# A change to a kernel

A Trainium2 kernel in raw Bass. Each change is traced through the code before it is run; then its result is given, and at the end why.

## The inputs

The reference program's inputs, by name, type and shape:

~~~text
x: float32 [1, 1024, 128]
ctx_1024: float32 [1, 6404, 128]
g_xattn: float32 [1]
g_ffn: float32 [1]
L0_xattn_Wq: float32 [128, 128]
L0_xattn_Wkv: float32 [16, 128]
L0_xattn_Wc: float32 [128, 128]
L0_ffn_rW1: float32 [128, 512]
L0_ffn_rb1: float32 [512]
L0_ffn_rW2: float32 [512, 512]
L0_ffn_rb2: float32 [512]
L0_ffn_rW3: float32 [512, 8]
L0_ffn_rb3: float32 [8]
L0_ffn_eW1: float32 [8, 128, 512]
L0_ffn_eb1: float32 [8, 512]
L0_ffn_eW2: float32 [8, 512, 128]
L0_ffn_eb2: float32 [8, 128]
~~~

## The kernel

This version passes the check below. Parts that the changes do not touch are left out, as marked.

~~~python
from contextlib import ExitStack
import concourse.bass as bass
from concourse import mybir
F32 = mybir.dt.float32
F32R = mybir.dt.float32r
U32 = mybir.dt.uint32
ALU = mybir.AluOpType
ACT = mybir.ActivationFunctionType
AX = mybir.AxisListType
P = 128
D = 128
TOK = 1024
NT = TOK // P
# ... lines 14 to 18 left out
HALF = 512
NL = TOK // HALF
SCALE = 1.0 / (DH ** 0.5)
EPS = 1e-5
HID = 4 * D
KH = HID // P
E, TOPK = 8, 2
CAP = int(TOK / E * 1.25)
SLOTS = E * CAP
NS = SLOTS // P
NG, GH = 4, 4
RS = 32
W = 256
# ... lines 32 to 37 left out
CHUNK = max(e - b for b, e in CHUNKS)
NKG = -(-PAIRS // HALF)
LOWEST = -3.0e38
# ... lines 41 to 48 stand in the diff
    outf = out.rearrange("a l d -> (a l) d")
    with ExitStack() as stack:
        def sb(name, shape, dt=F32):
            return stack.enter_context(nc.sbuf_tensor(name, shape, dt))
        def sem(name):
            return stack.enter_context(nc.semaphore(name))
        ps = stack.enter_context(nc.psum_tensor("ps", [P, 8 * HALF], F32))
        def bank(b, n=1):
            return ps[:, b * HALF:(b + n) * HALF]
        ident = sb("ident", [P, P])
        ones = sb("ones", [P, P])
        below = sb("below", [P, P])
        x_sb = sb("x_sb", [P, NT, D])
# ... lines 62 to 68 stand in the diff
        stats = sb("stats", [P, NT, 6])
        mv = sb("mv", [P, NT, 2])
        var_eps = sb("var_eps", [P, NT])
# ... lines 72 to 74 left out
        iota8_i = sb("iota8_i", [P, E], mybir.dt.int32)
        rw1_sb = sb("rw1_sb", [P, HID])
        rw2_sb = sb("rw2_sb", [P, KH, HID])
# ... lines 78 to 85 stand in the diff
        kv_nat = sba("kv_nat", [P, NKV, 2, D])
        shared = sba("shared", [P, 4 * PAIRS], F32R)
        kvt_hi = (shared[:, 0:PAIRS], shared[:, PAIRS:2 * PAIRS])
        kvt_lo = (shared[:, 2 * PAIRS:3 * PAIRS], shared[:, 3 * PAIRS:4 * PAIRS])
# ... lines 90 to 96 stand in the diff
        q_rows = sba("q_rows", [P, NG, TOK], F32R)
        with ExitStack() as early:
            gain = early.enter_context(nc.sbuf_tensor("gain", [P, 3, CHUNK], F32))
            q_nat = early.enter_context(nc.sbuf_tensor("q_nat", [P, NT, D], F32))
            q_a = early.enter_context(nc.sbuf_tensor("q_a", [P, HALF], F32R))
        k_blk = sba("k_blk", [P, GH, TOK], F32R)
# ... lines 103 to 120 left out
        seen_f = sba("seen_f", [P, NT + 1])
        n_rows = sba("n_rows", [1, 1], mybir.dt.int32)
        slot = sba("slot", [P, NT])
# ... lines 124 to 132 stand in the diff
        row_f = sba("row_f", [P, NT])
        row_u = sba("row_u", [P, NT], U32)
        uses = sba("uses", [P, NT])
# ... lines 136 to 153 left out
        mem = kv_flat[:, 16 * W:16 * W + TOK].rearrange("p (t d) -> p t d", t=NT)
        memT = kv_flat[:, 16 * W + TOK:16 * W + 2 * TOK]
        rden = sba("rden", [P, H])
# ... lines 157 to 189 stand in the diff
        s_small = sem("small_loaded"); s_wql = sem("wq_loaded"); s_w = sem("weights_loaded")
        s_const = sem("pool_consts"); s_zero = sem("zero_written")
        s_cT = sem("consts_transposed"); s_cs = sem("consts_copied")
        s_ve = sem("variance_ready"); s_rstd = sem("rstd_ready"); s_xn = sem("xn_ready")
        s_xT = sem("xn_transposed"); s_xTs = sem("xnT_copied"); s_qp = sem("q_projected")
        s_qhi = sem("q_hi_ready"); s_qlo = sem("q_lo_ready")
        s_kvT = sem("kv_transposed"); s_khi = sem("kvt_hi_ready"); s_klo = sem("kvt_lo_ready")
        s_sc = sem("scores_ready"); s_scd = sem("score_gains_product"); s_rl = sem("gains_ready"); s_qn = sem("q_nat_ready"); s_pair = [sem("pair0_gathered"), sem("pair1_gathered")]; s_kd = sem("pairs_differenced"); s_qnp = sem("q_nat_product"); s_dots = sem("pair_products_ready"); s_odd = sem("odd_ready"); s_kz = sem("key_blocks_zeroed"); s_scu = sem("scores_used"); s_idx = sem("idx_ready")
        s_diag = sem("diag_ready"); s_row = sem("id_row_product"); s_rowc = sem("id_row_copied")
        s_q4 = sem("q_rows_product"); s_qa = sem("q_rows_rounded"); s_q4u = sem("q_rows_ready")
        s_first = sem("first_ready"); s_slot = sem("slots_product"); s_pk = sem("picks_ready")
        s_rows = sem("rows_product"); s_count = sem("row_count_ready"); s_idxc = sem("row_list_ready")
        s_mem = [sem(f"mem_gathered{j}") for j in range(4)]
        s_mT = sem("mem_transposed"); s_mTs = sem("memT_copied"); s_mkv = sem("mkv_product")
        s_ka = sem("keys_rounded"); s_kb = sem("mkv_ready")
        s_p1 = sem("logits_for_max_ready"); s_p1u = sem("logits_for_max_used")
        s_nmrow = [sem(f"minus_max_row{L}") for L in range(NQ)]
        s_lg = sem("logits_ready"); s_ex = sem("probs_ready"); s_avd = sem("av_done"); s_avc = sem("av_copied")
        s_avT = sem("av_transposed"); s_att = sem("att_ready"); s_attT = sem("att_transposed"); s_attTs = sem("attT_copied")
        s_wc = sem("projected"); s_x1 = sem("x1_ready")
# ... lines 210 to 223 stand in the diff
        def max_jobs(T):
            units = H // (2 if T <= 4 else 1)
            jobs = []
# ... lines 227 to 252 left out
        def _(sp):
# ... lines 254 to 260 left out
            sp.dma_start(rw1_sb[:], rW1).then_inc(s_w, 16)
            sp.dma_start(rw2_sb[:], rW2.rearrange("(k p) n -> p k n", p=P)).then_inc(s_w, 16)
            sp.dma_start(rw3_sb[:], rW3.rearrange("(k p) n -> p k n", p=P)).then_inc(s_w, 16)
            sp.dma_start(ew1_sb[:], eW1.rearrange("e c h -> c e h")).then_inc(s_w, 16)
            sp.dma_start(ew2_sb[:], eW2.rearrange("e (k p) c -> p e k c", p=P)).then_inc(s_w, 16)
            def minus_max_rows(T):
                for q, done in enumerate(max_turns(T)):
                    sp.wait_ge(s_p1u, done)
                    cols = slice(q * W, (q + 1) * W)
                    for r, src in ((3 * DH, nm_hi), (3 * DH + 1, nm_lo)):
# ... lines 271 to 285 stand in the diff
            def link(ins):
                n[0] += 1
                ins.then_inc(s_pool, 1)
                pool.wait_ge(s_pool, n[0])
            link(pool.memset(ident[:], 0.0))
            pool.affine_select(out=ident[:], in_=ident[:], compare_op=ALU.not_equal, fill=1.0, base=0,
                               pattern=[[-1, P]], channel_multiplier=1).then_inc(s_const, 1)
            link(pool.memset(ones[:], 1.0))
            pool.affine_select(out=below[:], in_=ones[:], compare_op=ALU.is_gt, fill=0.0, base=0,
                               pattern=[[1, P]], channel_multiplier=-1).then_inc(s_const, 1)
            link(pool.memset(minus_half[:], -0.5))
            for j in range(6):
                pool.wait_ge(s_kv[j], 16)
                r, tiles = (P, slice(j * KV_PIECE, (j + 1) * KV_PIECE)) if j < 5 else (TAIL, slice(NKV - 1, NKV))
                pool.tensor_tensor(kv_nat[0:r, tiles, 1, :], kv_nat[0:r, tiles, 1, :], kv_nat[0:r, tiles, 0, :],
                                   ALU.subtract).then_inc(s_kd, 1)
# ... lines 302 to 304 left out
            link(pool.iota(iota8_i[:], pattern=[[1, E]], base=0, channel_multiplier=0))
            pool.tensor_copy(iota8[:], iota8_i[:]).then_inc(s_const, 1)
            link(pool.memset(not_earlier[:], 0.0))
            link(pool.affine_select(out=not_earlier[:], in_=not_earlier[:], compare_op=ALU.is_gt, fill=-FAR,
# ... lines 309 to 315 stand in the diff
                link(pool.tensor_scalar(ge[:, j:j + 1], rr[:], float(RS), -float(RS), ALU.is_ge, ALU.mult))
                link(pool.tensor_tensor(rr[:], rr[:], ge[:, j:j + 1], ALU.add))
            for k, r in enumerate((DH, 2 * DH, 3 * DH, 3 * DH + 2)):
                link(pool.tensor_scalar(ge[:, 4 + k:5 + k], rr[:], float(r), None, ALU.is_ge))
            link(pool.tensor_tensor(q_low[:], ge[:, 4:5], ge[:, 5:6], ALU.subtract))
            link(pool.tensor_tensor(k_low[:], ge[:, 5:6], ge[:, 6:7], ALU.subtract))
            link(pool.tensor_tensor(k_one[:], ge[:, 6:7], ge[:, 7:8], ALU.subtract))
            link(pool.tensor_scalar(q_sgn[:], q_low[:], -2.0, 1.0, ALU.mult, ALU.add))
            link(pool.tensor_scalar(k_sgn[:], k_low[:], -2.0, 1.0, ALU.mult, ALU.add))
            link(pool.memset(wq_rep[:], 0.0))
            pool.memset(wk_rep[:], 0.0).then_inc(s_const, 1)
            link(pool.memset(first[:], 0.0))
# ... lines 328 to 335 stand in the diff
                pool.indirect_dma_start(out=pair[:, b2, :], out_offset=None, in_=kv_pairs,
                                        in_offset=bass.IndirectOffsetOnAxis(ap=at8[:, b2, 0:1], axis=0)
                                        ).then_inc(s_pair[b2], 16)
                pool.wait_ge(s_pair[b2], 16 * (i // 2 + 1))
                link(pool.tensor_tensor(pair[:, b2, D:], pair[:, b2, D:], pair[:, b2, 0:D], ALU.subtract))
                pool.wait_ge(s_qn, NL)
                pool.tensor_tensor(pair[:, b2, 0:D], pair[:, b2, D:], q_nat[:, i, :], ALU.mult).then_inc(s_dots, 1)
# ... lines 343 to 346 left out
            def gather(T):
                pool.wait_ge(s_idxc, 1)
                for t in range(T):
                    if t >= 4:
                        pool.wait_ge(s_mT, t - 3)
                    pool.indirect_dma_start(out=mem[:, t, :], out_offset=None, in_=kv,
                                            in_offset=bass.IndirectOffsetOnAxis(ap=row_u[:, t:t + 1], axis=0)
                                            ).then_inc(s_mem[t % 4], 16)
# ... lines 355 to 373 stand in the diff
            act.dma_start(wkv_nat[:], Wkv).then_inc(s_small, 16)
# ... lines 375 to 385 stand in the diff
                act.wait_ge(s_xT, n + 1)
                act.copy(xnT[:, n * HALF:(n + 1) * HALF], bank(6 + n)).then_inc(s_xTs, 1)
            for n in range(NL):
                act.wait_ge(s_qp, n + 1)
                act.copy(q_hi[:, n * HALF:(n + 1) * HALF], bank(6 + n)).then_inc(s_qhi, 1)
            for n in range(NL):
                act.wait_ge(s_qnp, n + 1)
                act.copy(q_nat[:, 4 * n:4 * n + 4, :], bank(6 + n).rearrange("p (t e) -> p t e", t=4)).then_inc(s_qn, 1)
            def round_kv(jobs):
                for k in jobs:
                    g, part = divmod(k, 2)
# ... lines 397 to 432 left out
            def attention_act(T):
                for t in range(T + 1):
# ... lines 435 to 437 left out
                    if t:
# ... lines 439 to 442 left out
                        act.activation(k_a[:, (t - 1) % 2, :], ps[:, b * HALF:b * HALF + P], ACT.Identity,
                                       scale=k_sgn[:, 0:1], bias=k_one[:, 0:1]).then_inc(s_ka, 1)
# ... lines 445 to 451 left out
                for period in range(1, NQ + 2):
                    for s in range(steps):
# ... lines 454 to 456 left out
                        if period <= NQ:
# ... lines 458 to 460 left out
                            for b in range(GH // HB):
                                act.wait_ge(s_lg, n + 1)
                                act.activation(probs[:, u % 2, b * HB:(b + 1) * HB, :], bank(4 + n % 2), ACT.Exp,
                                               scale=SCALE).then_inc(s_ex, 1)
# ... lines 465 to 467 left out
                            copy_av(u // T - 1)
            by_count(act, attention_act)
# ... lines 470 to 475 stand in the diff
                    act.wait_ge(s_h1, n + 1)
                    act.activation(h1[:, k, L * HALF:(L + 1) * HALF], bank(n % 4), ACT.Relu,
                                   bias=consts[:, C_B + E * KH + k:C_B + E * KH + k + 1]).then_inc(s_h1s, 1)
                    n += 1
            n = 0
            for L in range(NL):
                for k in range(KH):
                    act.wait_ge(s_h2, n + 1)
# ... lines 484 to 505 stand in the diff
            def link(ins):
                n[0] += 1
                ins.then_inc(s_dve, 1)
                dve.wait_ge(s_dve, n[0])
            def layernorm(src, phase):
                if phase == 0:
                    for i in range(NT):
                        n[0] += 1
                        dve.bn_stats(stats[:, i, :], src[:, i, :]).then_inc(s_dve, 1)
                    dve.wait_ge(s_dve, n[0])
# ... lines 516 to 531 left out
            def kvt_lows(jobs):
                for k in jobs:
                    g, part = divmod(k, 2)
# ... lines 535 to 558 left out
            def low_queries(k):
                g, half = k // NL, k % NL
# ... lines 561 to 566 left out
            for i in range(NT):
# ... lines 568 to 588 left out
                dve.max_index(at8[:, b2, :], best8[:, b2, :], m_all[b2]).then_inc(s_idx, 1)
# ... lines 590 to 593 left out
            dve.sem_inc(s_first, 1)
            dve.wait_ge(s_slot, 1)
            sl = ps[:, 6 * HALF + P:6 * HALF + P + NT + 1]
# ... lines 597 to 603 stand in the diff
                                          op0=ALU.mult, op1=ALU.add))
            link(dve.tensor_scalar(slot_p[:], slot_p[:], float(P), None, ALU.add))
            link(dve.tensor_tensor(pick_t[:, :, 1, :], iota1[:, 0:NT].unsqueeze(1).broadcast_to([P, NT, NT]),
                                   slot_t[:].unsqueeze(2).broadcast_to([P, NT, NT]), ALU.is_equal))
            link(dve.tensor_tensor(pick_t[:, :, 0, :], pick_t[:, :, 1, :],
                                   idxf[:].unsqueeze(2).broadcast_to([P, NT, NT]), ALU.mult))
            for i in range(NT):
                dve.tensor_scalar(pick_p[:, i, :], iota1[:], slot_p[:, i:i + 1], None, ALU.is_equal).then_inc(s_pk, 1)
# ... lines 612 to 619 left out
            def attention_dve(T):
                n = [0]
                def link(ins):
                    n[0] += 1
                    ins.then_inc(s_dveb, 1)
                    dve.wait_ge(s_dveb, n[0])
                for t in range(T):
# ... lines 627 to 629 left out
                    dve.tensor_scalar(junk[:], id_row[:], row_f[:, t:t + 1], 0.0, ALU.is_equal, ALU.add,
                                      accum_out=uses[:, t:t + 1]).then_inc(s_dveb, 1)
# ... lines 632 to 662 left out
                for period in range(1, NQ + 2):
                    for s in range(steps):
                        if period >= 2 and s >= 2 and s % 2 == 0 and (s - 2) // 4 < TQ:
# ... lines 666 to 673 left out
                            else:
                                dve.wait_ge(s_wc, i + 1)
                                dve.scalar_tensor_tensor(out=x1[:, i, :], in0=ps[:, 7 * HALF:7 * HALF + D],
                                                         scalar=gates[:, 0:1], in1=x_sb[:, i, :],
                                                         op0=ALU.mult, op1=ALU.add).then_inc(s_x1, 1)
                                dve.wait_ge(s_x1, i + 1)
                                link(dve.bn_stats(stats[:, i, :], x1[:, i, :]))
                                link(dve.bn_aggr(mv[:, i, :], stats[:, i, :]))
                        for m in (jobs_at(T, (period - 1) * steps + s) if period <= NQ else ()):
# ... lines 683 to 734 stand in the diff
            pe.wait_ge(s_const, 1)
            pe.wait_ge(s_wql, 16)
            pe.transpose(ps[:, b5 + C_WQ:b5 + C_WQ + D], wq_nat[:], ident[:]).then_inc(s_cT, 1)
            for half in range(NL):
                pe.wait_ge(s_xn, 4 * (half + 1))
                for t in range(4):
                    last = pe.transpose(ps[:, (6 + half) * HALF + t * P:(6 + half) * HALF + (t + 1) * P],
                                        xn[:, 4 * half + t, :], ident[:])
                last.then_inc(s_xT, 1)
            pe.wait_ge(s_cs, 1)
            for half in range(NL):
                pe.wait_ge(s_xTs, half + 1)
                pe.matmul(bank(6 + half), consts[:, C_WQ:C_WQ + D], xnT[:, half * HALF:(half + 1) * HALF],
                          start=True, stop=True).then_inc(s_qp, 1)
            for half in range(NL):
                pe.wait_ge(s_qlo, half + 1)
                for t in range(4):
                    last = pe.matmul(ps[:, (6 + half) * HALF + t * P:(6 + half) * HALF + (t + 1) * P],
                                     xnT[:, half * HALF + t * P:half * HALF + (t + 1) * P], consts[:, C_WQ:C_WQ + D],
                                     start=True, stop=True)
                last.then_inc(s_qnp, 1)
            def small_operands():
                pe.wait_ge(s_const, 2)
                pe.wait_ge(s_small, 16 * 9)
# ... lines 759 to 768 stand in the diff
                for k in jobs:
                    g, part = divmod(k, 2)
# ... lines 771 to 774 left out
                    for t in range(4 * g, min(4 * g + 4, NKV)):
# ... lines 776 to 778 left out
                        last = pe.transpose(ps[:, col:col + r], kv_nat[0:r, t, part, :], ident[0:r, 0:r])
                    last.then_inc(s_kvT, 1)
# ... lines 781 to 786 left out
            for i in range(NT):
# ... lines 788 to 806 left out
                g, half = i // NL, i % NL
# ... lines 808 to 824 left out
            def attention_pe(T):
# ... lines 826 to 876 left out
                for period in range(1, NQ + 2):
                    for s in range(steps):
# ... lines 879 to 900 left out
                        if period >= 2 and s >= 1 and (s - 1) // 4 < TQ:
                            i = TQ * (period - 2) + (s - 1) // 4
                            part = (s - 1) % 4
                            if part == 0:
# ... lines 905 to 907 left out
                                for g in range(NG):
                                    last = pe.transpose(ps[:, b7 + g * P:b7 + (g + 1) * P],
# ... lines 910 to 920 left out
            for half in range(NL):
                pe.wait_ge(s_xn, NT + 4 * (half + 1))
                for t in range(4):
                    last = pe.transpose(ps[:, (6 + half) * HALF + t * P:(6 + half) * HALF + (t + 1) * P],
# ... lines 925 to 937 left out
            for L in range(NL):
                for k in range(KH):
                    pe.wait_ge(s_h1s, NL * KH if n >= 4 else KH + max(0, n + 1))
                    if n >= 4:
                        pe.wait_ge(s_h2s, n - 3)
                    for c in range(KH):
                        last = pe.matmul(bank(n % 4), rw2_sb[:, c, k * P:(k + 1) * P], h1[:, c, L * HALF:(L + 1) * HALF],
                                         start=(c == 0), stop=(c == KH - 1))
                    last.then_inc(s_h2, 1)
                    n += 1
            for i in range(NT):
                pe.wait_ge(s_h2s, KH * (i // 4 + 1))
                for c in range(KH):
                    last = pe.matmul(ps[:, 4 * HALF + i * E:4 * HALF + (i + 1) * E], h2[:, c, i * P:(i + 1) * P],
# ... lines 952 to 991 stand in the diff
    import numpy as _np
    import concourse.bacc as _bacc
# ... lines 994 to 1005 left out
~~~

## The check

Each version is built for the chip and then run in the instruction-level simulator with its race detector on. The run must end, and the outputs must be finite and agree with the reference within bounds. A version can fail by a data race, a semaphore race, a deadlock, NaN or inf, wrong values, a read of memory that it has not written, or a refusal by the build. The simulator fills memory that was never written with NaN and refuses most reads of bytes that still belong to an earlier tile. The race detector takes semaphore waits and drains, with what follows from them, as order. Queue order serves between TensorE's matmuls and transposes, except in the row-tile case below; on another engine it does not order a compute instruction's write after an earlier compute instruction's read, whatever the distance. It also counts as data races, when nothing orders them, two engines on one PSUM bank and 32-partition quadrant, reads included; two matmuls from different row tiles of one tiling mode into one bank and quadrant; and two Pool instructions in which different Q7 cores both read or both write the same 16 partitions, the cores being counted from each operand's start partition. A wait on an engine's compute instruction covers its earlier compute instructions. Most reads of SBUF or PSUM bytes last written under another tensor's name are refused, padding included.

## Change 1, to the kernel above

~~~diff
--- before.py
+++ after.py
@@ -41,8 +41,6 @@
 LEAD = 5
 FAR = 16384.0
 def program(nc, x, ctx_mem, g_xattn, g_ffn, Wq, Wkv, Wc, rW1, rb1, rW2, rb2, rW3, rb3, eW1, eb1, eW2, eb2, out):
-    dispatched = nc.dram_tensor("dispatched", (SLOTS, D), F32).ap()
-    expert_out = nc.dram_tensor("expert_out", (SLOTS, D), F32).ap()
     kv = ctx_mem.rearrange("a m d -> (a m) d")
     kv_pairs = ctx_mem.rearrange("a (r two) d -> (a r) (two d)", two=2)
     xf = x.rearrange("a l d -> (a l) d")
@@ -62,7 +60,6 @@
         consts = sb("consts", [P, HALF])
         C_WQ, C_WC, C_WKV, C_B, C_ROW = 0, 128, 256, 272, 320
         gates = sb("gates", [P, 2])
-        eb2_row = sb("eb2_row", [1, E, D])
         xn = sb("xn", [P, NT, D])
         xnT = sb("xnT", [P, TOK])
         x1 = sb("x1", [P, NT, D])
@@ -78,8 +75,9 @@
         rw3_sb = sb("rw3_sb", [P, KH, E])
         ew1_sb = sb("ew1_sb", [P, E, HID])
         ew2_sb = sb("ew2_sb", [P, E, KH, D])
-        zero = sb("zero", [P, NS, D])
-        disp = zero
+        iota_i = sb("iota_i", [P, P], mybir.dt.int32)
+        iota1 = sb("iota1", [P, P])
+        thr = sb("thr", [P, NS])
         attention = ExitStack()
         def sba(name, shape, dt=F32):
             return attention.enter_context(nc.sbuf_tensor(name, shape, dt))
@@ -90,7 +88,7 @@
         wq_nat = sba("wq_nat", [P, D])
         wkv_nat = sba("wkv_nat", [2 * DH, D])
         wc_nat = sba("wc_nat", [P, D])
-        bias_nat = sba("bias_nat", [E * KH + 2 * KH, P])
+        bias_nat = sba("bias_nat", [E * KH + 2 * KH + E, P])
         row10 = sba("row10", [1, E + 2])
         wq_rep = sba("wq_rep", [P, H, RS])
         wk_rep = sba("wk_rep", [P, GH, RS])
@@ -124,9 +122,6 @@
         above = sba("above", [P, NT, NT])
         slot_t = sba("slot_t", [P, NT])
         slot_p = sba("slot_p", [P, NT])
-        iota_i = sba("iota_i", [P, P], mybir.dt.int32)
-        iota1 = sba("iota1", [P, P])
-        thr = sba("thr", [P, NT])
         pick_t = sba("pick_t", [P, NT, 2, NT])
         pad = sba("pad", [P, NT])
         valid = sba("valid", [P, NT])
@@ -157,33 +152,46 @@
         att = sba("att", [P, D])
         attT = sba("attT", [P, P])
         attention.close()
-        h1 = sb("h1", [P, KH, TOK])
-        h2 = sb("h2", [P, KH, TOK])
+        with ExitStack() as hidden:
+            h1 = hidden.enter_context(nc.sbuf_tensor("h1", [P, KH, TOK], F32))
+            h2 = hidden.enter_context(nc.sbuf_tensor("h2", [P, KH, TOK], F32))
+        get = sb("get", [P, NS, TOK], F32R)
         r8 = sb("r8", [P, NT, E])
         m8 = sb("m8", [P, NT, 8])
         i8 = sb("i8", [P, NT, 8], U32)
-        i8f = sb("i8f", [P, NT, TOPK])
+        i8f = sb("i8f", [P, TOPK, NT])
         e8 = sb("e8", [P, NT, 8])
-        nm8 = sb("nm8", [P, NT])
+        below_top = sb("below_top", [P, NT, 8])
         sum8 = sb("sum8", [P, NT])
         rs8 = sb("rs8", [P, NT])
         pick = sb("pick", [P, TOPK, NT, E])
-        mask = sb("mask", [P, NT, E])
-        seen = sb("seen", [P, NT, E])
-        pos = sb("pos", [P, NT, E])
+        counts = [sb(f"counts{k}", [P, 4 + NT, E]) for k in range(4)]
         scr = sb("scr", [P, TOPK, NT, E])
-        place = sb("place", [P, TOPK, NT])
-        keep = sb("keep", [P, TOPK, NT])
-        lost = sb("lost", [P, TOPK, NT])
-        dest = sb("dest", [P, TOPK, NT])
-        dest_put = sb("dest_put", [P, TOPK, NT], U32)
-        dest_get = sb("dest_get", [P, TOPK, NT], U32)
+        place = sb("place", [P, TOPK * NT])
+        keep = sb("keep", [P, TOPK * NT])
+        dest = sb("dest", [P, TOPK * NT])
+        slot1 = sb("slot1", [P, TOPK * NT])
+        above_s = sb("above_s", [P, TOPK * NT, NS])
+        slot_a = sb("slot_a", [P, TOPK * NT])
+        slot_b = sb("slot_b", [P, TOPK * NT])
         tmpw = sb("tmpw", [P, TOPK, NT])
-        weight = sb("weight", [P, TOPK, NT])
+        weight = sb("weight", [P, TOPK * NT])
+        tok1_i = sb("tok1_i", [P, TOK], mybir.dt.int32)
+        tok1_row = sb("tok1_row", [P, TOK])
+        tok1_i8 = sb("tok1_i8", [P, NT], mybir.dt.int32)
+        tok1 = sb("tok1", [P, NT])
+        pick_a = sb("pick_a", [P, TOPK * NT, 3, NS])
+        pick_b = sb("pick_b", [P, TOPK * NT, P])
+        info = sb("info", [P, 2, NS])
+        info_diag = sb("info_diag", [P, NS, P])
+        tok_of = sb("tok_of", [P, SLOTS])
+        xn_hi = sb("xn_hi", [P, NT, D], F32R)
+        xn_lo = sb("xn_lo", [P, NT, D], F32R)
+        put = sb("put", [P, 4, SLOTS], F32R)
         dT = sb("dT", [P, SLOTS])
         hh = sb("hh", [P, 2, KH, CAP])
-        eo = sb("eo", [P, SLOTS // 80, D])
-        got = sb("got", [P, TOPK, NT, D])
+        eoT = sb("eoT", [P, SLOTS])
+        eo = sb("eo", [P, NS, 2, D], F32R)
         acc = sb("acc", [P, NT, D])
         fin = sb("fin", [P, NT, D])
         s_x = sem("x_loaded"); s_kv = [sem(f"kv_loaded{j}") for j in range(6)]
@@ -210,14 +218,20 @@
         s_dve = sem("dve_step"); s_dveb = sem("dve_attention_step"); s_act = sem("act_step"); s_pool = sem("pool_step")
         s_h1 = sem("h1_products"); s_h1s = sem("h1_ready"); s_h2 = sem("h2_products"); s_h2s = sem("h2_ready")
         s_r = sem("router_logits"); s_rs = sem("router_logits_copied"); s_m8 = sem("router_sorted"); s_e8 = sem("router_exp")
-        s_mask = sem("mask_ready"); s_pos = sem("positions_ready"); s_dest = sem("dest_ready")
-        s_put = sem("tokens_put"); s_disp = sem("dispatched_loaded")
-        s_dT = sem("dispatched_transposed"); s_dTs = sem("dT_copied")
+        s_mask = sem("mask_ready"); s_pos = sem("positions_ready"); s_tok = sem("token_numbers_ready")
+        s_xh = sem("xn_hi_ready"); s_xl = sem("xn_lo_ready"); s_pb = sem("place_picks_ready"); s_in = sem("info_product")
+        s_idg = sem("info_diag_ready"); s_tr = sem("tok_of_product"); s_trc = sem("tok_of_ready")
+        s_put = sem("put_ready"); s_putu = sem("put_used")
+        s_dT = sem("dispatched_product"); s_dTs = sem("dT_copied")
         s_e1 = sem("expert_hidden_products"); s_e1s = sem("expert_hidden_ready")
-        s_e2 = sem("expert_out_products"); s_e2s = sem("expert_out_ready"); s_eo = sem("expert_out_stored")
-        s_got = sem("expert_rows_got"); s_fin = sem("rows_ready"); s_out = sem("out_stored")
+        s_e2 = sem("expert_out_products"); s_e2s = sem("expert_out_ready")
+        s_eT = sem("expert_out_turned"); s_eh = sem("expert_rows_rounded"); s_eo = sem("expert_rows_ready")
+        s_cmb = sem("combined"); s_fin = sem("out_rows_ready"); s_out = sem("out_stored")
         block = stack.enter_context(nc.Block())
         KV_PIECE = 5
+        done_with = [[t for t in range(NS) if e * CAP < (t + 1) * P <= (e + 1) * CAP] for e in range(E)]
+        groups = [e for e in range(E) if done_with[e]]
+        combine_at = lambda i: ((0, 1, 2, 7)[i // 2] * HALF + (i % 2) * 2 * D)
         def turns(c):
             upto = [2 * -(-e // HALF) for _, e in CHUNKS] + [2 * NKG]
             return range(0 if c < 0 else upto[c], upto[c + 1])
@@ -271,15 +285,11 @@
                         sp.dma_start(q_rows[r:P:RS, :, cols].bitcast(F32), src[:, cols].bitcast(F32)
                                      ).then_inc(s_nmrow[q], 16)
             by_count(sp, minus_max_rows)
-            sp.wait_ge(s_put, 16 * TOPK * NT)
-            sp.dma_start(disp[:], dispatched.rearrange("(t p) d -> p t d", p=P)).then_inc(s_disp, 16)
-            for e in range(E):
-                sp.wait_ge(s_e2s, e + 1)
-                sp.dma_start(expert_out[e * CAP:(e + 1) * CAP, :].rearrange("(t p) d -> p t d", p=80),
-                             eo[0:80, 2 * e:2 * e + 2, :]).then_inc(s_eo, 16)
-            sp.wait_ge(s_fin, NT)
-            sp.dma_start(outf.rearrange("(t p) d -> p t d", p=P), fin[:]).then_inc(s_out, 16)
-            sp.wait_ge(s_out, 16)
+            for c in range(NT // 2):
+                sp.wait_ge(s_fin, 2 * c + 2)
+                sp.dma_start(outf[2 * c * P:2 * (c + 1) * P, :].rearrange("(t p) d -> p t d", p=P),
+                             fin[:, 2 * c:2 * c + 2, :]).then_inc(s_out, 16)
+            sp.wait_ge(s_out, 16 * NT // 2)
         @block.gpsimd
         def _(pool):
             n = [0]
@@ -309,7 +319,7 @@
                                     base=0, pattern=[[-1, P]], channel_multiplier=1))
             link(pool.iota(iota_i[:], pattern=[[1, P]], base=1, channel_multiplier=0))
             link(pool.tensor_copy(iota1[:], iota_i[:]))
-            link(pool.tensor_scalar(thr[:], iota1[:, 0:NT], float(P), -float(P), ALU.mult, ALU.add))
+            link(pool.tensor_scalar(thr[:], iota1[:, 0:NS], float(P), -float(P), ALU.mult, ALU.add))
             link(pool.iota(part_i[:], pattern=[[0, 1]], base=0, channel_multiplier=1))
             link(pool.tensor_copy(rr[:], part_i[:]))
             for j in range(1, GH):
@@ -328,8 +338,6 @@
             link(pool.memset(seen_f[:], 0.0))
             link(pool.memset(hits_a[:], 0.0))
             pool.memset(v_ext[:], 0.0).then_inc(s_const, 1)
-            link(pool.memset(zero[:], 0.0))
-            pool.dma_start(dispatched.rearrange("(t p) d -> p t d", p=P), zero[:]).then_inc(s_zero, 16)
             for i in range(NT):
                 b2 = i % 2
                 pool.wait_ge(s_idx, i + 1)
@@ -355,19 +363,15 @@
             by_count(pool, gather)
             pool.wait_ge(s_ve, 2)
             pool.tensor_tensor(rstd[:], var_eps[:], minus_half[:], ALU.pow).then_inc(s_rstd, 1)
-            pool.wait_ge(s_dest, 1)
-            pool.wait_ge(s_zero, 16)
-            for k in range(TOPK):
-                for i in range(NT):
-                    pool.indirect_dma_start(out=dispatched, out_offset=bass.IndirectOffsetOnAxis(
-                        ap=dest_put[:, k, i:i + 1], axis=0), in_=xn[:, i, :], in_offset=None,
-                        bounds_check=SLOTS - 1, oob_is_err=False).then_inc(s_put, 16)
-            pool.wait_ge(s_eo, 16 * E)
-            for k in range(TOPK):
-                for i in range(NT):
-                    pool.indirect_dma_start(out=got[:, k, i, :], out_offset=None, in_=expert_out,
-                                            in_offset=bass.IndirectOffsetOnAxis(ap=dest_get[:, k, i:i + 1], axis=0)
-                                            ).then_inc(s_got, 16)
+            link(pool.iota(tok1_i8[:], pattern=[[P, NT]], base=1, channel_multiplier=1))
+            link(pool.tensor_copy(tok1[:], tok1_i8[:]))
+            for k in range(4):
+                link(pool.memset(counts[k][:], 0.0))
+            pool.sem_inc(s_tok, 1)
+            pool.wait_ge(s_xh, NL)
+            pool.tensor_tensor(xn_lo[:], xn[:], xn_hi[:], ALU.subtract).then_inc(s_xl, 1)
+            link(pool.iota(tok1_i[:], pattern=[[1, TOK]], base=1, channel_multiplier=0))
+            pool.tensor_copy(tok1_row[:], tok1_i[:]).then_inc(s_tok, 1)
         @block.scalar
         def _(act):
             act.dma_start(wq_nat[:], Wq).then_inc(s_wql, 16)
@@ -375,11 +379,11 @@
             act.dma_start(wc_nat[:], Wc).then_inc(s_small, 16)
             act.dma_start(bias_nat[0:E * KH, :], eb1.rearrange("e (k p) -> (e k) p", p=P)).then_inc(s_small, 16)
             act.dma_start(bias_nat[E * KH:E * KH + KH, :], rb1.rearrange("(k p) -> k p", p=P)).then_inc(s_small, 16)
-            act.dma_start(bias_nat[E * KH + KH:, :], rb2.rearrange("(k p) -> k p", p=P)).then_inc(s_small, 16)
+            act.dma_start(bias_nat[E * KH + KH:E * KH + 2 * KH, :], rb2.rearrange("(k p) -> k p", p=P)).then_inc(s_small, 16)
             act.dma_start(row10[0:1, 0:E], rb3.rearrange("(a e) -> a e", a=1)).then_inc(s_small, 16)
             act.dma_start(row10[0:1, E:E + 1], g_xattn.rearrange("(a e) -> a e", a=1)).then_inc(s_small, 16)
             act.dma_start(row10[0:1, E + 1:E + 2], g_ffn.rearrange("(a e) -> a e", a=1)).then_inc(s_small, 16)
-            act.dma_start(eb2_row[:], eb2.rearrange("(a e) d -> a e d", a=1)).then_inc(s_small, 16)
+            act.dma_start(bias_nat[E * KH + 2 * KH:, :], eb2).then_inc(s_small, 16)
             act.wait_ge(s_cT, 1)
             act.copy(consts[:, 0:D], ps[:, 5 * HALF:5 * HALF + D]).then_inc(s_cs, 1)
             for n in range(NL):
@@ -470,6 +474,7 @@
             for n in range(NL):
                 act.wait_ge(s_xT, NL + n + 1)
                 act.copy(xnT[:, n * HALF:(n + 1) * HALF], bank(6 + n)).then_inc(s_xTs, 1)
+                act.copy(xn_hi[:, 4 * n:4 * n + 4, :], xn[:, 4 * n:4 * n + 4, :]).then_inc(s_xh, 1)
             n = 0
             for L in range(NL):
                 for k in range(KH):
@@ -484,22 +489,29 @@
                     act.activation(h2[:, k, L * HALF:(L + 1) * HALF], bank(n % 4), ACT.Relu,
                                    bias=consts[:, C_B + E * KH + KH + k:C_B + E * KH + KH + k + 1]).then_inc(s_h2s, 1)
                     n += 1
-            for i in range(NT):
-                act.wait_ge(s_m8, i + 1)
-                act.activation(e8[:, i, :], m8[:, i, :], ACT.Exp, bias=nm8[:, i:i + 1],
-                               accum_out=sum8[:, i:i + 1]).then_inc(s_e8, 1)
-            for g in range(3):
-                w = min(4, NS - 4 * g) * P
-                act.wait_ge(s_dT, g + 1)
-                act.copy(dT[:, g * HALF:g * HALF + w], ps[:, g * HALF:g * HALF + w]).then_inc(s_dTs, 1)
-            for e in range(E):
-                for k in range(KH):
+            act.wait_ge(s_m8, 1)
+            act.activation(e8[:], below_top[:], ACT.Exp).then_inc(s_e8, 1)
+            for b in range(3):
+                w = min(HALF, SLOTS - b * HALF)
+                act.wait_ge(s_tr, b + 1)
+                act.copy(tok_of[:, b * HALF:b * HALF + w], ps[:, b * HALF:b * HALF + w]).then_inc(s_trc, 1)
+            for b in range(3):
+                w = min(HALF, SLOTS - b * HALF)
+                act.wait_ge(s_dT, 1)
+                act.copy(dT[:, b * HALF:b * HALF + w], ps[:, b * HALF:b * HALF + w]).then_inc(s_dTs, 1)
+            for e in range(E + 2):
+                for k in (range(KH) if e < E else ()):
                     if k == 0 and e >= 2:
                         act.wait_ge(s_e2, e - 1)
                     act.wait_ge(s_e1, KH * e + k + 1)
                     b = 3 + (KH * e + k) % 2
                     act.activation(hh[:, e % 2, k, :], ps[:, b * HALF:b * HALF + CAP], ACT.Relu,
                                    bias=consts[:, C_B + KH * e + k:C_B + KH * e + k + 1]).then_inc(s_e1s, 1)
+                if e >= 2 and e - 2 in groups:
+                    act.wait_ge(s_eT, groups.index(e - 2) + 1)
+                    for n, t in enumerate(done_with[e - 2]):
+                        act.activation(eo[:, t, 0, :], ps[:, 6 * HALF + n * P:6 * HALF + (n + 1) * P], ACT.Identity,
+                                       scale=info[:, 1, t:t + 1]).then_inc(s_eh, 1)
         @block.vector
         def _(dve):
             n = [0]
@@ -597,7 +609,7 @@
             dve.tensor_copy(n_rows[:], sl[0:1, NT:NT + 1]).then_inc(s_count, 1)
             link(dve.scalar_tensor_tensor(out=slot[:], in0=sl[:, 0:NT], scalar=1.0, in1=first[:, 0:NT],
                                           op0=ALU.add, op1=ALU.mult))
-            link(dve.tensor_tensor(above[:], thr[:].unsqueeze(1).broadcast_to([P, NT, NT]),
+            link(dve.tensor_tensor(above[:], thr[:, 0:NT].unsqueeze(1).broadcast_to([P, NT, NT]),
                                    slot[:].unsqueeze(2).broadcast_to([P, NT, NT]), ALU.is_lt))
             link(dve.tensor_reduce(slot_t[:], above[:], AX.X, ALU.add))
             link(dve.scalar_tensor_tensor(out=slot_p[:], in0=slot_t[:], scalar=-float(P), in1=slot[:],
@@ -683,52 +695,99 @@
                             max_job(m)
             by_count(dve, attention_dve)
             layernorm(x1, 1)
-            for i in range(NT):
-                dve.wait_ge(s_r, NT)
-                link(dve.tensor_tensor(r8[:, i, :], ps[:, 4 * HALF + i * E:4 * HALF + (i + 1) * E],
-                                       consts[:, C_ROW:C_ROW + E], ALU.add))
-                link(dve.max(m8[:, i, :], r8[:, i, :]))
-                link(dve.max_index(i8[:, i, :], m8[:, i, :], r8[:, i, :]))
-                dve.tensor_scalar(nm8[:, i:i + 1], m8[:, i, 0:1], -1.0, None, ALU.mult).then_inc(s_m8, 1)
-            link(dve.tensor_copy(i8f[:], i8[:, :, 0:TOPK]))
+            dve.wait_ge(s_r, NT)
+            link(dve.tensor_tensor(r8[:], ps[:, 4 * HALF:4 * HALF + NT * E].rearrange("p (t e) -> p t e", t=NT),
+                                   consts[:, C_ROW:C_ROW + E].unsqueeze(1).broadcast_to([P, NT, E]), ALU.add))
+            for i in range(NT):
+                n[0] += 1
+                dve.max(m8[:, i, :], r8[:, i, :]).then_inc(s_dve, 1)
+            dve.wait_ge(s_dve, n[0])
+            dve.tensor_tensor(below_top[:], m8[:], m8[:, :, 0:1].broadcast_to([P, NT, 8]), ALU.subtract).then_inc(s_m8, 1)
+            for i in range(NT):
+                n[0] += 1
+                dve.max_index(i8[:, i, :], m8[:, i, :], r8[:, i, :]).then_inc(s_dve, 1)
+            dve.wait_ge(s_dve, n[0])
+            link(dve.tensor_copy(i8f[:], i8[:, :, 0:TOPK].rearrange("p t k -> p k t")))
             for k in range(TOPK):
                 link(dve.tensor_tensor(pick[:, k], iota8[:].unsqueeze(1).broadcast_to([P, NT, E]),
-                                       i8f[:, :, k:k + 1].broadcast_to([P, NT, E]), ALU.is_equal))
-            link(dve.tensor_tensor(mask[:], pick[:, 0], pick[:, 1], ALU.add))
-            link(dve.memset(seen[:, 0, :], 0.0))
-            for i in range(1, NT):
-                link(dve.tensor_tensor(seen[:, i, :], seen[:, i - 1, :], mask[:, i - 1, :], ALU.add))
+                                       i8f[:, k, :].unsqueeze(2).broadcast_to([P, NT, E]), ALU.is_equal))
+            dve.wait_ge(s_tok, 1)
+            link(dve.tensor_tensor(counts[0][:, 4:, :], pick[:, 0], pick[:, 1], ALU.add))
+            for k in range(3):
+                link(dve.tensor_tensor(counts[k + 1][:, 4:, :], counts[k][:, 4:, :],
+                                       counts[k][:, 4 - 2 ** k:4 - 2 ** k + NT, :], ALU.add))
             dve.sem_inc(s_mask, 1)
-            dve.wait_ge(s_pos, 1)
-            link(dve.tensor_copy(pos[:], ps[:, 5 * HALF:5 * HALF + NT * E].rearrange("p (t e) -> p t e", t=NT)))
-            for k in range(TOPK):
-                link(dve.tensor_tensor(scr[:, k], pick[:, k], pos[:], ALU.mult))
-            link(dve.tensor_reduce(place[:], scr[:], AX.X, ALU.add))
-            link(dve.tensor_scalar(keep[:], place[:], float(CAP), None, ALU.is_lt))
-            link(dve.tensor_scalar(lost[:], keep[:], -float(SLOTS), float(SLOTS), ALU.mult, ALU.add))
-            for k in range(TOPK):
-                link(dve.scalar_tensor_tensor(out=dest[:, k, :], in0=i8f[:, :, k], scalar=float(CAP),
-                                              in1=place[:, k, :], op0=ALU.mult, op1=ALU.add))
-            link(dve.tensor_tensor(dest_put[:], dest[:], lost[:], ALU.add))
-            dve.sem_inc(s_dest, 1)
-            link(dve.tensor_tensor(dest_get[:], dest[:], keep[:], ALU.mult))
-            dve.wait_ge(s_e8, NT)
+            dve.wait_ge(s_e8, 1)
+            link(dve.tensor_reduce(sum8[:], e8[:], AX.X, ALU.add))
             link(dve.reciprocal(rs8[:], sum8[:]))
             link(dve.tensor_scalar(rs8[:], rs8[:], gates[:, 1:2], None, ALU.mult))
             for k in range(TOPK):
-                link(dve.tensor_tensor(tmpw[:, k, :], e8[:, :, k], rs8[:], ALU.mult))
-            link(dve.tensor_tensor(weight[:], tmpw[:], keep[:], ALU.mult))
-            dve.sem_inc(s_dest, 1)
-            for e in range(E):
-                dve.wait_ge(s_e2, e + 1)
-                b = 5 + e % 2
-                dve.tensor_copy(eo[0:80, 2 * e:2 * e + 2, :], ps[0:80, b * HALF:b * HALF + 2 * D]).then_inc(s_e2s, 1)
-            dve.wait_ge(s_got, 16 * TOPK * NT)
-            for i in range(NT):
-                link(dve.scalar_tensor_tensor(out=acc[:, i, :], in0=got[:, 0, i, :], scalar=weight[:, 0, i:i + 1],
-                                              in1=x1[:, i, :], op0=ALU.mult, op1=ALU.add))
-                dve.scalar_tensor_tensor(out=fin[:, i, :], in0=got[:, 1, i, :], scalar=weight[:, 1, i:i + 1],
-                                         in1=acc[:, i, :], op0=ALU.mult, op1=ALU.add).then_inc(s_fin, 1)
+                n[0] += 1
+                dve.tensor_tensor(tmpw[:, k, :], e8[:, :, k], rs8[:], ALU.mult).then_inc(s_dve, 1)
+            dve.wait_ge(s_pos, 1)
+            pos = ps[:, 5 * HALF:5 * HALF + NT * E].rearrange("p (t e) -> p t e", t=NT)
+            for k in range(TOPK):
+                n[0] += 1
+                dve.tensor_tensor(scr[:, k], pick[:, k], pos, ALU.mult).then_inc(s_dve, 1)
+            dve.wait_ge(s_dve, n[0])
+            link(dve.tensor_reduce(place[:], scr[:].rearrange("p k t e -> p (k t) e"), AX.X, ALU.add))
+            n[0] += 1
+            dve.tensor_scalar(keep[:], place[:], float(CAP), None, ALU.is_lt).then_inc(s_dve, 1)
+            link(dve.scalar_tensor_tensor(out=dest[:], in0=i8f[:].rearrange("p k t -> p (k t)"), scalar=float(CAP),
+                                          in1=place[:], op0=ALU.mult, op1=ALU.add))
+            n[0] += 1
+            dve.tensor_tensor(weight[:], tmpw[:].rearrange("p k t -> p (k t)"), keep[:], ALU.mult).then_inc(s_dve, 1)
+            link(dve.scalar_tensor_tensor(out=slot1[:], in0=dest[:], scalar=1.0, in1=keep[:],
+                                          op0=ALU.add, op1=ALU.mult))
+            kt = TOPK * NT
+            link(dve.tensor_tensor(above_s[:], thr[:].unsqueeze(1).broadcast_to([P, kt, NS]),
+                                   slot1[:].unsqueeze(2).broadcast_to([P, kt, NS]), ALU.is_lt))
+            link(dve.tensor_reduce(slot_a[:], above_s[:], AX.X, ALU.add))
+            n[0] += 1
+            dve.tensor_tensor(pick_a[:, :, 2, :], iota1[:, 0:NS].unsqueeze(1).broadcast_to([P, kt, NS]),
+                              slot_a[:].unsqueeze(2).broadcast_to([P, kt, NS]), ALU.is_equal).then_inc(s_dve, 1)
+            link(dve.scalar_tensor_tensor(out=slot_b[:], in0=slot_a[:], scalar=-float(P), in1=slot1[:],
+                                          op0=ALU.mult, op1=ALU.add))
+            link(dve.tensor_scalar(slot_b[:], slot_b[:], float(P), None, ALU.add))
+            for k in range(TOPK):
+                n[0] += 1
+                dve.tensor_tensor(pick_a[:, k * NT:(k + 1) * NT, 0, :], pick_a[:, k * NT:(k + 1) * NT, 2, :],
+                                  tok1[:].unsqueeze(2).broadcast_to([P, NT, NS]), ALU.mult).then_inc(s_dve, 1)
+            link(dve.tensor_tensor(pick_a[:, :, 1, :], pick_a[:, :, 2, :],
+                                   weight[:].unsqueeze(2).broadcast_to([P, kt, NS]), ALU.mult))
+            for i in range(kt):
+                dve.tensor_scalar(pick_b[:, i, :], iota1[:], slot_b[:, i:i + 1], None, ALU.is_equal).then_inc(s_pb, 1)
+            dve.wait_ge(s_in, 1)
+            link(dve.tensor_copy(info[:].rearrange("p k s -> p (k s)"), ps[:, 5 * HALF:5 * HALF + 2 * NS]))
+            for t in range(NS):
+                dve.tensor_scalar(info_diag[:, t, :], ident[:], info[:, 0, t:t + 1], None, ALU.mult).then_inc(s_idg, 1)
+            dve.wait_ge(s_trc, 3)
+            for i in range(NT):
+                if i >= 4:
+                    dve.wait_ge(s_putu, i - 3)
+                dve.tensor_scalar(put[:, i % 4, :], tok_of[:], tok1[:, i:i + 1], None, ALU.is_equal).then_inc(s_put, 1)
+            dve.wait_ge(s_tok, 2)
+            rows_done = 0
+            for e in range(E + 2):
+                for t in (done_with[e] if e < E else ()):
+                    dve.tensor_scalar(get[:, t, :], tok1_row[:], info[:, 0, t:t + 1], None, ALU.is_equal)
+                if 1 <= e <= E:
+                    dve.wait_ge(s_e2, e)
+                    dve.tensor_scalar(eoT[:, (e - 1) * CAP:e * CAP], ps[:, 5 * HALF:5 * HALF + CAP],
+                                      consts[:, C_B + (E + 2) * KH + e - 1:C_B + (E + 2) * KH + e], None, ALU.add
+                                      ).then_inc(s_e2s, 1)
+                if e >= 2 and e - 2 in groups:
+                    for k, t in enumerate(done_with[e - 2]):
+                        rows_done += 1
+                        dve.wait_ge(s_eh, rows_done)
+                        dve.scalar_tensor_tensor(out=eo[:, t, 1, :], in0=ps[:, 6 * HALF + k * P:6 * HALF + (k + 1) * P],
+                                                 scalar=info[:, 1, t:t + 1], in1=eo[:, t, 0, :].bitcast(F32),
+                                                 op0=ALU.mult, op1=ALU.subtract).then_inc(s_eo, 1)
+            for i in range(NT):
+                dve.wait_ge(s_cmb, i // 2 + 1)
+                c = combine_at(i)
+                link(dve.tensor_tensor(acc[:, i, :], ps[:, c:c + D], x1[:, i, :], ALU.add))
+                dve.tensor_tensor(fin[:, i, :], ps[:, c + D:c + 2 * D], acc[:, i, :], ALU.add).then_inc(s_fin, 1)
         @block.tensor
         def _(pe):
             b5, b7 = 5 * HALF, 7 * HALF
@@ -759,10 +818,8 @@
                 pe.wait_ge(s_klo, 2 * NKG)
                 pe.transpose(ps[:, b7 + C_WC:b7 + C_WC + D], wc_nat[:], ident[:])
                 pe.transpose(ps[:, b7 + C_WKV:b7 + C_WKV + 2 * DH], wkv_nat[:], ident[0:2 * DH, 0:2 * DH])
-                nb = E * KH + 2 * KH
+                nb = E * KH + 2 * KH + E
                 pe.transpose(ps[:, b7 + C_B:b7 + C_B + nb], bias_nat[:], ident[0:nb, 0:nb])
-                pe.matmul(ps[:, b7 + C_B + nb:b7 + C_ROW], ones[0:1, :], ones[0:1, 0:C_ROW - C_B - nb],
-                          start=True, stop=True)
                 pe.matmul(ps[:, b7 + C_ROW:b7 + C_ROW + 10], ones[0:1, :], row10[:], start=True, stop=True
                           ).then_inc(s_cT, 1)
             def turn_kv(jobs):
@@ -952,40 +1009,70 @@
                                      rw3_sb[:, c, :], start=(c == 0), stop=(c == KH - 1))
                 last.then_inc(s_r, 1)
             pe.wait_ge(s_mask, 1)
-            pe.matmul(ps[:, 5 * HALF:5 * HALF + NT * E], below[:], mask[:].rearrange("p t e -> p (t e)"),
+            pe.matmul(ps[:, 5 * HALF:5 * HALF + NT * E], below[:], counts[0][:, 4:, :].rearrange("p t e -> p (t e)"),
                       start=True, stop=False)
-            pe.matmul(ps[:, 5 * HALF:5 * HALF + NT * E], ones[:], seen[:].rearrange("p t e -> p (t e)"),
-                      start=False, stop=True).then_inc(s_pos, 1)
-            pe.wait_ge(s_disp, 16)
-            for g in range(3):
-                for t in range(4 * g, min(4 * g + 4, NS)):
-                    last = pe.transpose(ps[:, t * P:(t + 1) * P], disp[:, t, :], ident[:])
-                last.then_inc(s_dT, 1)
-            pe.wait_ge(s_dTs, 3)
-            def expert_out_rows(e):
-                for half in range(2):
-                    b = 5 + e % 2
-                    o = ps[0:80, b * HALF + half * D:b * HALF + (half + 1) * D]
-                    if half == 0:
-                        pe.wait_ge(s_e1s, KH * (e + 1))
-                        if e >= 2:
-                            pe.wait_ge(s_e2s, e - 1)
+            pe.matmul(ps[:, 5 * HALF:5 * HALF + NT * E], ones[:],
+                      counts[3][:, 3:3 + NT, :].rearrange("p t e -> p (t e)"), start=False, stop=True).then_inc(s_pos, 1)
+            for i in range(TOPK * NT):
+                pe.wait_ge(s_pb, i + 1)
+                last = pe.matmul(ps[:, 5 * HALF:5 * HALF + 2 * NS], pick_b[:, i, :],
+                                 pick_a[:, i, 0:2, :].rearrange("p k s -> p (k s)"), start=(i == 0),
+                                 stop=(i == TOPK * NT - 1))
+            last.then_inc(s_in, 1)
+            for b in range(3):
+                for t in range(4 * b, min(4 * b + 4, NS)):
+                    pe.wait_ge(s_idg, t + 1)
+                    last = pe.matmul(ps[:, t * P:(t + 1) * P], ones[:], info_diag[:, t, :], start=True, stop=True)
+                last.then_inc(s_tr, 1)
+            pe.wait_ge(s_trc, 3)
+            pe.wait_ge(s_xl, 1)
+            for i in range(NT):
+                pe.wait_ge(s_put, i + 1)
+                for part in (xn_hi, xn_lo):
+                    for b in range(0, SLOTS, HALF):
+                        w = min(HALF, SLOTS - b)
+                        last = pe.matmul(ps[:, b:b + w], part[:, i, :], put[:, i % 4, b:b + w],
+                                         start=(i == 0 and part is xn_hi), stop=(i == NT - 1 and part is xn_lo))
+                last.then_inc(s_putu, 1)
+                if i == NT - 1:
+                    pe.wait_ge(s_putu, NT)
+                    pe.sem_inc(s_dT, 1)
+            rows_done, started = 0, False
+            for e in range(E + 3):
+                if e < E:
+                    pe.wait_ge(s_dTs, -(-(e + 1) * CAP // HALF))
                     for k in range(KH):
-                        pe.matmul(o, hh[:, e % 2, k, half * 80:half * 80 + 80], ew2_sb[:, e, k, :],
-                                  start=(k == 0), stop=False)
-                    last = pe.matmul(o, ones[0:1, 0:80], eb2_row[0:1, e, :], start=False, stop=True)
-                last.then_inc(s_e2, 1)
-            for e in range(E):
-                for k in range(KH):
-                    m = KH * e + k
-                    if m >= 2:
-                        pe.wait_ge(s_e1s, m - 1)
-                    b = 3 + m % 2
-                    pe.matmul(ps[:, b * HALF:b * HALF + CAP], ew1_sb[:, e, k * P:(k + 1) * P], dT[:, e * CAP:(e + 1) * CAP],
-                              start=True, stop=True).then_inc(s_e1, 1)
-                if e:
-                    expert_out_rows(e - 1)
-            expert_out_rows(E - 1)
+                        m = KH * e + k
+                        if m >= 2:
+                            pe.wait_ge(s_e1s, m - 1)
+                        b = 3 + m % 2
+                        pe.matmul(ps[:, b * HALF:b * HALF + CAP], ew1_sb[:, e, k * P:(k + 1) * P],
+                                  dT[:, e * CAP:(e + 1) * CAP], start=True, stop=True).then_inc(s_e1, 1)
+                if 1 <= e <= E:
+                    pe.wait_ge(s_e1s, KH * e)
+                    if e >= 2:
+                        pe.wait_ge(s_e2s, e - 1)
+                    for k in range(KH):
+                        last = pe.matmul(ps[:, 5 * HALF:5 * HALF + CAP], ew2_sb[:, e - 1, k, :], hh[:, (e - 1) % 2, k, :],
+                                         start=(k == 0), stop=(k == KH - 1))
+                    last.then_inc(s_e2, 1)
+                if e >= 3 and e - 3 in groups:
+                    for t in done_with[e - 3]:
+                        rows_done += 1
+                        pe.wait_ge(s_eo, rows_done)
+                        for i in range(NT):
+                            c = combine_at(i)
+                            last = pe.matmul(ps[:, c:c + 2 * D], get[:, t, i * P:(i + 1) * P],
+                                             eo[:, t].rearrange("p k d -> p (k d)"), start=(t == 0 and i % 2 == 0),
+                                             stop=(t == NS - 1 and i % 2 == 1), skip_group_check=True)
+                            if t == NS - 1 and i % 2 == 1:
+                                last.then_inc(s_cmb, 1)
+                if e >= 2 and e - 2 in groups:
+                    pe.wait_ge(s_e2s, e - 1)
+                    pe.wait_ge(s_eo, rows_done)
+                    for n, t in enumerate(done_with[e - 2]):
+                        last = pe.transpose(ps[:, 6 * HALF + n * P:6 * HALF + (n + 1) * P], eoT[:, t * P:(t + 1) * P], ident[:])
+                    last.then_inc(s_eT, 1)
 _INS = ['x', 'ctx_1024', 'g_xattn', 'g_ffn', 'L0_xattn_Wq', 'L0_xattn_Wkv', 'L0_xattn_Wc', 'L0_ffn_rW1', 'L0_ffn_rb1',
         'L0_ffn_rW2', 'L0_ffn_rb2', 'L0_ffn_rW3', 'L0_ffn_rb3', 'L0_ffn_eW1', 'L0_ffn_eb1', 'L0_ffn_eW2', 'L0_ffn_eb2']
 def kernel(**inputs):
~~~

### Trace

**Step 1. The hunks in order.**
- DRAM tensors `dispatched` and `expert_out` go, as do `eb2_row`, `zero` and `disp`.
- `iota_i`, `iota1` and `thr` (now NS wide) become permanent; `bias_nat` grows by E rows.
- `h1` and `h2` sit in a closed stack; `get` takes that space.
- New routing buffers: `counts`, `pick_a`, `pick_b`, `info`, `tok_of`, `xn_hi`, `xn_lo`, `put`, `eoT`; `eo` is reshaped.
- New semaphores and `done_with`, `groups`, `combine_at`.
- SP: four output stores. Pool: iotas, counts zeroed, `xn_lo`. ACT: `xn_hi`, one Exp, `tok_of`, `dT`, `eo[:, t, 0]` out of bank 6.
- DVE: routing rewritten, `get`, `eoT` from bank 5, `eo[:, t, 1]` out of bank 6, final sums from banks 0, 1, 2, 7.
- PE: position and info products in bank 5, token rows and dispatch in banks 0 to 2, experts in 3, 4 and 5, turns in 6, combine in 0, 1, 2, 7.

**Step 2. Does the final SBUF region fit?** Bytes per partition: `get` 40960, `put` 20480, `eo` 10240, `pick_b` 8192, `tok1_i` and `tok1_row` 8192, `xn_hi` and `xn_lo` 8192, `acc` and `fin` 8192, `dT`, `hh`, `eoT`, `tok_of`, `info_diag` 5120 each, the small ones about 7200. That is about 137200. The visible permanent tensors add about 64600. About 201800 stands against about 212,800 usable, with a few left-out names small by their look. No refusal is visible here.

**Step 3. Bias layout.** nb = 32 + 8 + 8 = 48, and C_B + 48 = 320 = C_ROW, so removing the filler matmul leaves no gap. Expert bias column: C_B + 40 + (e − 1), which is row 40 + (e − 1) of `bias_nat`, where `eb2` is loaded. The count of nine small DMAs is unchanged.

**Step 4. Prefix counts.** `counts[k+1]` adds `counts[k]` shifted by 2**k: starts 3, 2, 0 for k = 0, 1, 2. Pool zeroes the pads, then `pool.sem_inc(s_tok, 1)` follows linked memsets, and DVE waits for 1. `counts[3][:, 3:3+NT]` is the exclusive sum over tiles, with index 3 zero. The position is the within-tile `below` product plus that sum. It agrees with the old `seen`.

**Step 5. Bank 5 routing handover.** PE writes positions and increments `s_pos`; DVE reads them in `scr`, then waits on `s_dve`. The info product waits on `s_pb`, whose first increment is later on DVE, so the read precedes the write. DVE's `info` copy waits on `s_in`. Expert output reaches bank 5 only after waits on `s_put`, later than that copy. Closed.

**Step 6. Banks 0 to 2 and `put`.** ACT reads bank b after `s_tr` b+1, and PE waits `s_trc` 3 before overwriting. For i = 4, `put[:, 0]` waits `s_putu` 1. After i = 7, PE waits `s_putu` 8 and gives `s_dT`. The first combine at PE e = 3 writes banks 0, 1, 2 and 7. By then only `s_dTs` 2 has been asked for, but `pe.wait_ge(s_e1s, ...)` covers ACT's third copy, which ACT issues before any expert activation.

**Step 7. Are `get` writes without an increment visible?** `get[:, t, :]` is written in DVE trip e, and `eo[:, t, 1, :]` with its `s_eo` increment comes two trips later. PE waits `s_eo` rows_done before reading `get`; a wait on a later DVE instruction covers the earlier one. The overlaid `h1` and `h2` reads ended before `s_r` reached NT.

**Step 8. `done_with` by hand, CAP = 160.** e = 0: 128 falls in (0, 160], so [0]. e = 1: [1]. e = 2: [2]. e = 3: 512 and 640 both lie in (480, 640], so [3, 4]. e = 4: [5]; 5: [6]; 6: [7]. e = 7: 1152 and 1280, so [8, 9]. Two groups hold two tiles, both put in bank 6 at columns 0:128 and 128:256.

**Step 9. Bank 6 with one tile.** Group 0: PE turns tile 0 and increments `s_eT`. ACT waits `s_eT` 1, reads columns 0:128, increments `s_eh` to 1. DVE waits `s_eh` 1, reads the same columns, increments `s_eo`. The next turn waits `pe.wait_ge(s_eo, rows_done)`, which at PE e = 3 is 1. Each engine has the bank alone.

**Step 10. Bank 6 with two tiles.** Group 3, ACT trip e = 5: after `act.wait_ge(s_eT, 4)` come two activations with no wait between them. The first reads columns 0:128 for t = 3 and raises `s_eh` to 4; the second reads 128:256 for t = 4 and raises it to 5. DVE trip e = 5: rows_done goes from 3 to 4, `dve.wait_ge(s_eh, rows_done)` asks for 4, and the `scalar_tensor_tensor` reads `ps[:, 6 * HALF:6 * HALF + P]`. Does anything order ACT's t = 4 read before it? The wait for 4 is met by the t = 3 activation alone. DVE's earlier wait `s_e2` 5 speaks of PE and of hidden activations that ACT issued before. Does anything hold ACT's t = 4 read until DVE is done? ACT has no wait on DVE there. So ACT reads bank 6, all quadrants, while DVE may read bank 6 in those quadrants. The Trainium skill's PSUM page states that two engines on one bank and quadrant collide even when both read and the columns are disjoint. Group 7 (t = 8, 9) repeats it.

**Step 11. Remaining places.** Combine: bank-opening `start` only at t = 0 with i even, which clears the bank's bits; the odd half then overwrites at t = 0 and adds after. `s_cmb` is raised at the last tile for odd i, and DVE reads bank 0 while PE is in bank 1. Loop ends: PE e = 10 handles group 7 after DVE and ACT trip 9, and no cycle of waits appears. SP asks 64 from four stores. Values: `eo` low part is product minus rounded high part, which is right.

**Step 12. Weighing.** Space, values and waits trace clean apart from bank 6. The unordered ACT and DVE reads in groups 3 and 7 follow from the printed waits on any schedule, since ordering and not timing decides. The forecast is a data race, a PSUM bank conflict between ACT's t = 4 activation and DVE's t = 3 read.

Verdict before the run: it fails with a data race (chance of passing: 4 in 100).

### Result

The version failed with a data race.

~~~text
PsumBankConflict: PSUM bank conflict (core 0): DVE READ(ps) and the earlier Activation READ(ps) both use PSUM bank 6, partitions 0-31, and nothing orders them: the earlier instruction is Activation instruction #297 and engine DVE is only synchronized with Activation instructions through #296.
Prior Instruction I-2210 : ACT Activation out=[dt.float32r@eo_set+1024:[[2560, 128], [1, 128]]] in=[dt.float32@ps_set+3200:[[4096, 128], [1, 128]], 0, dt.float32@info_set+14:[[20, 128], [1, 1]], 0] func=ActivationFunctionType.Identity  update:S[expert_rows_rounded]++1
Current Instruction I-3918 : DVE TensorScalarPtr wait:S[expert_rows_rounded]>=4 out=[dt.float32r@eo_set+896:[[2560, 128], [1, 128]]] in=[dt.float32@ps_set+3072:[[4096, 128], [1, 128]], dt.float32@info_set+13:[[20, 128], [1, 1]], dt.float32@eo_set+768:[[2560, 128], [1, 128]]] op0=AluOpType.mult reverse0=False op1=AluOpType.subtract reverse1=False apply_transpose=False is_tensor_scalar_addr=False is_scalar_tensor_tensor=True is_tensor_tensor_scan=False negate_second_output=False  update:S[expert_rows_ready]++1
~~~

## Trying a fix

Step 10 found this fault. Activation #297 is the t = 4 read (`info_set+14`, `ps_set+3200`); DVE's t = 3 read (`ps_set+3072`) waits only for `expert_rows_rounded` 4, which #296 meets. The repair counts the whole group before DVE's first read; groups 3 and 7 share the line.

~~~diff
--- before.py
+++ after.py
@@ -778,7 +778,7 @@
                                       ).then_inc(s_e2s, 1)
                 if e >= 2 and e - 2 in groups:
+                    rows_done += len(done_with[e - 2])
+                    dve.wait_ge(s_eh, rows_done)
                     for k, t in enumerate(done_with[e - 2]):
-                        rows_done += 1
-                        dve.wait_ge(s_eh, rows_done)
                         dve.scalar_tensor_tensor(out=eo[:, t, 1, :], in0=ps[:, 6 * HALF + k * P:6 * HALF + (k + 1) * P],
                                                  scalar=info[:, 1, t:t + 1], in1=eo[:, t, 0, :].bitcast(F32),
~~~

DVE now asks for 1, 2, 3, 5, 6, 7, 8 and 10, so both ACT reads of a group end before DVE touches bank 6. ACT waits for nothing from DVE between its two activations, so no cycle arises. PE's next turn still waits for every `s_eo`, which now also covers both ACT reads. Space and values do not change. The remaining risk is a later fault that this one hid, in the combine or the final sums; none shows in the printed waits. Chance of passing: 88 in 100.

The patched version passed the check.

The run confirms that both bank 6 conflicts are gone and that the rest of the change passes the check; the patched version was not run on a chip. The patch cures the fault and gives up only the overlap of DVE's first read with ACT's second in groups 3 and 7. The forecast's "which now also covers both ACT reads" is wrong on "now": DVE's second `s_eo` increment already followed the full `s_eh` count. One edit mends both groups.

## Why change 1 failed

The rule is that two engines which both read one PSUM bank and quadrant conflict when nothing orders the reads, even at disjoint columns. The check and the Trainium skill's PSUM page both give it. Before the change ACT's expert reads used banks 3 and 4, while DVE alone read banks 5 and 6. The skill reports `PSUM_COLLISION` and mostly wrong data when such reads overlap on trn2, so the kernel can also go wrong on a chip.

The trace in hindsight. Step 10 decided it and holds, with the tile groups of step 8. The recount agrees: `done_with` gives two tiles for e = 3 and e = 7, the bias columns end at 320, the listed SBUF sizes come to about 137200 bytes, and SP asks for 64. Step 2's fit rested partly on left-out tensors. The patched version, which differs only in the moved wait, settles that doubt under the check, together with the space, value and hand-over doubts of steps 3 to 9 and 11. The message stops at group 3; group 7 is known from the code.

To carry over. When two engines access tiles packed into one PSUM bank and quadrant, reads included, and a semaphore counts tiles, check that every pair of their accesses there is ordered one way or the other, and trace a group with more than one tile. Here that means that DVE's first read waits for ACT's last.
